# A change to a kernel

A Trainium2 kernel in raw Bass. Each change is traced through the code before it is run; then its result is given, and at the end why.

## The reference

~~~python
import numpy as np
import jax
import jax.numpy as jnp
def _softmax(x, axis=-1):
    return jax.nn.softmax(x, axis=axis)
def _gelu(x):
    return jax.nn.gelu(x, approximate=True)
def _silu(x):
    return jax.nn.silu(x)
def _sigmoid(x):
    return jax.nn.sigmoid(x)
def _layernorm(x, axis=-1, eps=1e-05):
    m = jnp.mean(x, axis=axis, keepdims=True)
    v = jnp.var(x, axis=axis, keepdims=True)
    return (x - m) / jnp.sqrt(v + eps)
def _scatter_add(tgt, idx, src, axis=0):
    return tgt.at[idx].add(src)
def _segment_sum(src, seg, n):
    return jax.ops.segment_sum(src, seg, n)
kernel_name = 'mk_adj_resnorm_d1_adj_r2_59599d'
def setup_inputs(seed: int=0):
    np.random.seed(seed)
    _w = jnp.asarray
    def _rec_inputs():
        import jax
        import jax.numpy as jnp
        _gk = jax.random.key(seed)
        x = -0.0002928 + 1 * jax.random.normal(jax.random.fold_in(_gk, 1), (4096, 256), jnp.float32)
        _a = jax.random.bernoulli(jax.random.fold_in(_gk, 2), 0.000488281, (4096, 4096))
        adj = _a.astype(jnp.int32)
        return (x, adj)
    x, adj = _rec_inputs()
    def _L0_gnn_setup():
        import jax, jax.numpy as jnp
        import numpy as np
        EPS = 1e-08
        key = jax.random.key(seed)
        k1, k2, k3 = jax.random.split(key, 3)
        N, IN_DIM, OUT_DIM = (4096, 256, 256)
        h = jax.random.normal(k1, (N, IN_DIM), dtype=jnp.float32)
        adj = jax.random.randint(k2, (N, N), 0, 2, dtype=jnp.int32)
        W = jax.random.normal(k3, (OUT_DIM, IN_DIM), dtype=jnp.float32) * (1.0 / np.sqrt(IN_DIM))
        return {'h': h, 'adj': adj, 'W': W}
    _L0_gnn_all = _L0_gnn_setup()
    _L0_gnn_in = {k: v for k, v in _L0_gnn_all.items() if k in ('W',)}
    del _L0_gnn_all
    return {'x': x, 'adj': adj, 'L0_gnn_W': _L0_gnn_in['W']}
def reference(x, adj, L0_gnn_W):
    import jax
    import jax.numpy as jnp
    def _L0_gnn_ref(h, adj, W):
        import jax, jax.numpy as jnp
        import numpy as np
        EPS = 1e-08
        Wh = h @ W.T
        N = Wh.shape[0]
        norms = jnp.linalg.norm(Wh, axis=1, keepdims=True)
        sim = Wh @ Wh.T / (norms * norms.T + EPS)
        mask = (adj > 0) | jnp.eye(N, dtype=bool)
        sim_masked = jnp.where(mask, sim, -jnp.inf)
        alpha = jax.nn.softmax(sim_masked, axis=1)
        return alpha @ Wh
    x = _layernorm(x + _L0_gnn_ref(x, adj, L0_gnn_W), axis=-1)
    return x
_drawn_inputs = setup_inputs
def setup_inputs(seed=0):
    import zlib
    import numpy as np
    out = dict(_drawn_inputs(seed))
    spreads = {}
    factors = {}
    for name, (base, spread) in spreads.items():
        noise = np.random.default_rng([zlib.crc32(name.encode()), seed]).standard_normal(out[name].shape)
        drawn = base * np.exp(spread * noise) if base else spread * noise
        out[name] = jnp.asarray(drawn.astype(out[name].dtype))
    for name, factor in factors.items():
        out[name] = (out[name] * factor).astype(out[name].dtype)
    return out
~~~

## The kernel

This version passes the check below. Parts that the changes do not touch are left out, as marked.

~~~python
from contextlib import ExitStack
import concourse.bass as bass
from concourse import mybir
ALU = mybir.AluOpType
ACT = mybir.ActivationFunctionType
AX = mybir.AxisListType
F32 = mybir.dt.float32
BF16 = mybir.dt.bfloat16
I32 = mybir.dt.int32
U32 = mybir.dt.uint32
P = 128
SIM_EPS = 1e-8
LN_EPS = 1e-5
TINY = 1e-30
WORDS = 256
BITS = 16
LO = 256.0
EXP_BITS = 0x7F800000
EXP_SHIFT = -256 * 135
KW = 16
KEYS = 3 * KW
DIRECT = 2
CH = DIRECT + 1
I_CODE, I_KEY, I_OFF, I_NORM, I_ROW = 0, KEYS, 2 * KEYS, 2 * KEYS + 1, 2 * KEYS + 2
INFO = 2 * KEYS + 3
E_NORM, E_ROW = 2, 3
NA = 4
QA = 3072
NT = 4
GR = 8
BATCHES = [(t, 4) for t in range(0, 28, 4)] + [(28, 2), (30, 2)]
PROJ = [20, 6, 6]
ROWS = 4
AFTER = {"pack": 1, "find": 1, "gather": 6, "product": 7, "dot": 8, "exp": 8, "mask": 9, "spread": 10, "sum": 11,
         "total": 11, "square": 12, "moments": 12, "var": 13, "shift": 14, "out": 15}
OC_V = 14
LISTS = [
    [[], ["p0"], ["r1", "mn"], ["p1", "sm"], ["r2", "d0", "p2", "d1"], ["r3", "lt"], ["v16", "v32"], ["rank"], ["code"], []],
    [[], ["offc", "end"], ["ge"], ["R"], [], [], ["einf", "s1"], ["hit"], ["hk"], ["red", "sh", "i0"]],
    [["li", "J"], [], [], [], [], [], [], [], [], []],
]
LIST_OPS = [op for part in LISTS for group in part for op in group]
def wait(eng, s, v):
    if not isinstance(v, int) or v > 0:
        eng.wait_ge(s, v)
def gnn_layer(nc, x, turned_x, adj, adj_own, turned_w, out):
    N, D = x.shape
    T = N // P
    K = D // P
    XC = 4
    XT = T // XC
    NC = 4
    CT = T // NC
    ROW = D + 2
    NB = len(BATCHES)
# ... lines 56 to 58 left out
    wh_rows = nc.dram_tensor("wh_rows", (N, ROW), F32, kind="Internal").ap()
    wh_t = wh_rows.rearrange("(p t) d -> p t d", p=P)
    batch_of = {}
    for b, (t0, nb) in enumerate(BATCHES):
        for j in range(nb):
            batch_of[t0 + j] = b
    last = [t0 + nb - 1 for t0, nb in BATCHES]
    SLOTS = T + AFTER["out"]
    def tiles(s, stage):
        return [t for t in range(T) if t + AFTER[stage] == s]
    def pairs(s, stage):
        return [t - 1 for t in range(1, T, 2) if t + AFTER[stage] == s]
    def batches(s, slot):
        return [b for b in range(NB) if last[b] + 1 + slot == s]
    def listed(b, op):
        return len(LIST_OPS) * b + LIST_OPS.index(op) + 1
    with ExitStack() as ctx:
        def sb(name, shape, dt=F32):
            return ctx.enter_context(nc.sbuf_tensor(name, shape, dt))
        def ps(name, shape, dt=F32):
            return ctx.enter_context(nc.psum_tensor(name, shape, dt))
        def sem(name):
            return ctx.enter_context(nc.semaphore(name))
# ... lines 82 to 94 left out
        X = sb("X", [P, T, D])
        Wh = sb("Wh", [P, T, ROW])
# ... lines 97 to 100 left out
        WT = sb("WT", [P, K, D])
        adjb = sb("adjb", [P, NA, N], I32)
        mask = sb("mask", [P, 2, N], BF16)
# ... lines 104 to 108 left out
        Kd = sb("Kd", [P, T, CH])
        below = sb("below", [P, NT, KW])
        valid = sb("valid", [P, T, KEYS], BF16)
        rank = sb("rank", [P, NT, KEYS])
        ends = sb("ends", [P, T])
        GE = sb("GE", [P, NT, P], BF16)
        R = sb("R", [P, 3, NT, P])
        slot1 = sb("slot1", [P, NT])
        hit = sb("hit", [P, NT, KEYS])
        key_e = sb("key_e", [P, NT, CH], I32)
        key_i = sb("key_i", [P, NT, CH], I32)
        key_l = sb("key_l", [P, NT, CH], I32)
        J = sb("J", [P, T, CH], I32)
        einf = sb("einf", [P, T, 4])
        G = sb("G", [P, GR, CH, ROW])
        junk = sb("junk", [P, 2, D])
        junk_a = sb("junk_a", [P, 2, D], BF16)
        dot = sb("dot", [P, T, CH])
        nn = sb("nn", [P, 2, CH])
# ... lines 128 to 134 left out
        dsq = sb("dsq", [P, T])
        ve = sb("ve", [P, T])
        nm = sb("nm", [P, T])
        lnv = sb("lnv", [P, T])
        rstd = sb("rstd", [P, T])
# ... lines 140 to 142 left out
        a_ps = [ps(f"a_ps{i}", [P, 512]) for i in range(2)]
        out_ps = [ps(f"out_ps{i}", [P, 512]) for i in range(2)]
# ... lines 145 to 154 left out
        wh_done = sem("wh_done")
# ... lines 156 to 168 left out
        find_s = sem("find_s")
        list_s = sem("list_s")
        norm_in = sem("norm_in")
        off_done = sem("off_done")
        info_done = sem("info_done")
        gathered = [sem(f"gathered{i}") for i in range(GR)]
        a_done = sem("a_done")
        dot_s = sem("dot_s")
        pair_s = sem("pair_s")
        exp_s = sem("exp_s")
        mask_s = sem("mask_s")
        diag_s = sem("diag_s")
        o_ready = sem("o_ready")
        o_set = sem("o_set")
        out_done = sem("out_done")
        u_s = sem("u_s")
        bn_s = sem("bn_s")
        mv_s = sem("mv_s")
        dsq_s = sem("dsq_s")
# ... lines 188 to 190 left out
        shift_s = sem("shift_s")
        yo_ready = sem("yo_ready")
# ... lines 193 to 197 left out
        CH_ = 512
        NCH = N // CH_
        B = CH_ // P
# ... lines 201 to 208 left out
        sm = sb("sm", [P, 4])
# ... lines 210 to 238 left out
        def overflowed(eng):
            eng.wait_ge(flag_ready, 1)
            return eng.value_load(flag[0:1, 0:1], min_val=0, max_val=1) > 0
        def wait_alone(eng, e, s, v):
            if not isinstance(v, int) or v > 0:
                eng.wait_ge(s, v)
                if not isinstance(v, int):
                    eng.sem_inc(passed[e], 1)
        def projected(s):
            lo = sum(PROJ[:s])
            return range(lo, lo + PROJ[s]) if s < len(PROJ) else range(0)
        def turned(s):
            return range(2 * (s - ROWS), 2 * (s - ROWS) + 1) if 0 <= s - ROWS < T // 2 else range(0)
        block = ctx.enter_context(nc.Block())
        @block.sync
        def _(sp):
            sp.dma_start(WT[:], turned_w).then_inc(w_loaded, 16)
            for q in range(XC):
                sp.dma_start(X[:, q * XT:q * XT + XT, :], turned_x[:, q * XT:q * XT + XT, :]).then_inc(x_loaded[q], 16)
            for i in range(NA):
                sp.dma_start(adjb[:, i, :], adj_t[:, i, :]).then_inc(adj_loaded[i], 16)
            for s in range(SLOTS):
                t = s + NA
                if t < T:
                    wait(sp, cmp_a, t - NA + 1)
                    wait(sp, cmp_v, t - NA + 1)
                    sp.dma_start(adjb[:, t % NA, :], adj_t[:, t, :]).then_inc(adj_loaded[t % NA], 16)
                for t in tiles(s, "out"):
                    wait(sp, yo_ready, t + 1)
                    sp.dma_start(out_t[:, t, :], X[:, t, :]).then_inc(stored, 16)
            sp.wait_ge(stored, 16 * T)
            with sp.If(overflowed(sp)):
                def tile(t):
                    wait(sp, tile_free, t + 1)
                    sp.dma_start(adj_row, adj_t[:, bass.ds(t, 1), :]).then_inc(row_loaded, 16)
                    sp.dma_start(x_d, x_t[:, bass.ds(t, 1), :]).then_inc(row_loaded, 16)
                    wait(sp, out_ready, t + 1)
                    sp.dma_start(out_t[:, bass.ds(t, 1), :], y_d).then_inc(tile_stored, 16)
                    wait(sp, tile_stored, 16 * t + 16)
                    sp.sem_inc(tile_free, 1)
                tile(0)
                with sp.Fori(1, T) as t:
                    tile(t)
        @block.gpsimd
        def _(pool):
# ... lines 284 to 324 left out
            for k in range(2):
                last = pool.tensor_copy(einf[:, :, k], Wh[:, :, D + 1])
            last.then_inc(einf_set, 1)
            pool.wait_ge(pool_c, 9)
            def norms(b):
                t0, nb = BATCHES[b]
                wait(pool, info_done, b - 1)
                pool.tensor_copy(info[:, b % 2, 0:nb, I_NORM], Wh[:, t0:t0 + nb, D + 1]).then_inc(norm_in, 1)
            norms(0)
            norms(1)
            pool.wait_ge(rows_stored, 16 * NC)
            for s in range(SLOTS):
                for t in [t for t in tiles(s, "spread") if t < OC_V]:
                    wait(pool, exp_s, t // 2 + 1)
                    wait(pool, list_s, listed(batch_of[t], "einf"))
                    wait(pool, out_done, t - 1)
                    pool.tensor_scalar(Oc[:, t % 2, :], row1_no[:], einf[:, t, E_ROW:E_ROW + 1], we[:, t, 2:3],
                                       ALU.is_equal, ALU.mult).then_inc(o_ready, 1)
                for t in tiles(s, "gather"):
                    b, g = batch_of[t], t % GR
                    wait(pool, list_s, listed(b, "J"))
                    if t == BATCHES[b][0] and b + 2 < NB:
                        norms(b + 2)
                    wait(pool, out_done, t - GR + 1)
                    for c in range(CH):
                        pool.indirect_dma_start(
                            out=G[:, g, c, :], out_offset=None, in_=wh_rows,
                            in_offset=bass.IndirectOffsetOnAxis(ap=J[:, t, c:c + 1].bitcast(U32), axis=0),
                            bounds_check=N - 1, oob_is_err=False).then_inc(gathered[g], 16)
        @block.tensor
        def _(pe):
            pe.wait_ge(const_done, 1)
            pe.wait_ge(w_loaded, 16)
            def project(t):
                if t % XT == 0:
                    wait(pe, x_loaded[t // XT], 16)
                wait(pe, wh_kept, t - 1)
                for k in range(K):
                    last = pe.matmul(out_ps[t % 2][:, 0:D], X[:, t, k * P:k * P + P], WT[:, k, :],
                                     start=k == 0, stop=k == K - 1)
                last.then_inc(wh_done, 1)
            def offsets(b):
                nb = BATCHES[b][1]
                wait(pe, list_s, listed(b, "rank"))
                pe.matmul(off_ps[:, 0:nb], tri[:], rank[:, 0:nb, KEYS - 1], start=True, stop=True).then_inc(off_done, 1)
            def select(b):
                t0, nb = BATCHES[b]
                wait(pe, list_s, listed(b, "R"))
                wait(pe, norm_in, b + 1)
                if b > 0:
                    wait(pe, list_s, listed(b - 1, "hk"))
                for j in range(nb):
                    last = pe.matmul(info_ps[:, j, :], R[:, b % 3, j, :], info[:, b % 2, j, :], start=True, stop=True)
                last.then_inc(info_done, 1)
            def sums(s):
                for t in tiles(s, "sum"):
                    g, o = t % GR, out_ps[t % 2][:, 0:D + 1]
                    wait(pe, diag_s, 3 * t + 3)
                    wait(pe, wh_kept, T)
                    wait(pe, u_s, t - 1)
                    wait(pe, dsq_s, t - 1)
                    pe.matmul(o, dg[:, t % 2, 2, :], Wh[:, t, 0:D + 1], start=True, stop=False)
                    for c in range(DIRECT):
                        pe.matmul(o, dg[:, t % 2, c, :], G[:, g, c, 0:D + 1], start=False, stop=False)
                    wait(pe, o_ready if t < OC_V else o_set, t + 1 if t < OC_V else t - OC_V + 1)
                    pe.matmul(o, Oc[:, t % 2, :], G[:, g, 2, 0:D + 1], start=False, stop=True).then_inc(out_done, 1)
            def rowed(t):
                wait(pe, x_kept, t // 2)
                for j in range(2):
                    for k in range(K):
                        last = pe.transpose(x_ps[:, j * D + k * P:j * D + k * P + P], X[:, t + j, k * P:k * P + P], ident[:])
                last.then_inc(x_rowed, 1)
            for s in range(SLOTS):
                for t in projected(s):
                    project(t)
                for t in tiles(s, "pack"):
                    if t == 0:
                        pe.wait_ge(const_done, 2)
                        pe.wait_ge(bits_done, 1)
                    wait(pe, cmp_a, t + 1)
                    wait(pe, cmp_v, t + 1)
                    wait(pe, find_s, t - 1)
                    for q in range(BITS):
                        pe.matmul(pack_ps[t % 2][:, 0:WORDS], bit_w[:, q, :], mask[:, t % 2, q * WORDS:q * WORDS + WORDS],
                                  start=q == 0, stop=False)
                    pe.matmul(pack_ps[t % 2][:, 0:WORDS], ones_b[:], bias_rows[:], start=False, stop=True).then_inc(packed, 1)
                for b in batches(s, 1):
                    offsets(b)
                sums(s)
                for t in tiles(s, "product"):
                    b = batch_of[t]
                    j = t - BATCHES[b][0]
                    wait(pe, list_s, listed(b, "R"))
                    wait(pe, dot_s, 3 * (t - 1))
                    pe.matmul(a_ps[t % 2][:, 0:D], R[:, b % 3, j, :], Wh[:, t, 0:D], start=True, stop=True).then_inc(a_done, 1)
                for b in batches(s, 1):
                    select(b)
                for t in turned(s):
                    rowed(t)
            pe.wait_ge(flag_s, 3)
            pe.matmul(off_ps[:, 0:1], ones[:], flag_f[:, 2:3], start=True, stop=True).then_inc(flag_ps, 1)
            with pe.If(overflowed(pe)):
                def tile(t):
                    wait(pe, lw_turning, t + 1)
                    wait(pe, WhT_kept, t)
                    for k in range(K):
                        last = pe.transpose(turn_ps[:, k * P:k * P + P], lw[:, k * P:k * P + P], ident[:])
                    last.then_inc(lw_turned, 1)
                    wait(pe, diag_ready, t + 1)
                    wait(pe, nrow_kept, t)
                    pe.matmul(nrow_ps[:, 0:P], ones[:], diag, start=True, stop=True).then_inc(nrow_done, 1)
# ... lines 436 to 438 left out
                def tile(t):
                    q = t * NCH
                    wait(pe, lw_ready, t + 1)
                    for c in range(NCH):
                        wait(pe, sim_ready, q + c)
                        for k in range(K):
                            last = pe.matmul(s_ps[:], lw[:, k * P:k * P + P], WhT[:, k, c * CH_:c * CH_ + CH_],
                                             start=k == 0, stop=k == K - 1)
                        last.then_inc(s_done, 1)
                        wait(pe, p_ready, q + c + 1)
                        wait(pe, pT_ready, q + c)
                        for b in range(B):
                            last = pe.transpose(pT_ps[:, b * P:b * P + P], pr[:, b * P:b * P + P], ident[:])
                        last.then_inc(pT_done, 1)
                        wait(pe, pT_ready, q + c + 1)
                        for b in range(B):
                            last = pe.matmul(pv_ps[:, 0:D + 1], pT[:, b * P:b * P + P], Wh[:, c * B + b, 0:D + 1],
                                             start=c == 0 and b == 0, stop=c == NCH - 1 and b == B - 1)
                        last.then_inc(pv_done, 1)
# ... lines 458 to 461 left out
        def _(act):
# ... lines 463 to 465 left out
            def square(t):
                wait(act, wh_kept, t + 1)
                wait(act, nsq_s, t - 1)
                act.activation(junk_a[:, t % 2, :], Wh[:, t, 0:D], ACT.Square, accum_out=nsq[:, t:t + 1]).then_inc(nsq_s, 1)
                if t % CT == CT - 1:
                    wait(act, nsq_s, t + 1)
                    act.activation(Wh[:, t - CT + 1:t + 1, D + 1], nsq[:, t - CT + 1:t + 1], ACT.Sqrt).then_inc(norm_kept, 1)
            def compare(t, h):
                lo = h * QA // 2
                if h == 0:
                    wait(act, adj_loaded[t % NA], 16 * (t // NA) + 16)
                    wait(act, packed, t - 1)
                part = act.activation(mask[:, t % 2, lo:lo + QA // 2], adjb[:, t % NA, lo:lo + QA // 2], ACT.Sign,
                                      bias=neg_half[:, 0:1])
                if h == 1:
                    part.then_inc(cmp_a, 1)
            for s in range(SLOTS):
# ... lines 483 to 491 left out
                    compare(s, 1)
                for t in some[cut + 2:]:
                    square(t)
                for t in tiles(s, "square"):
                    wait(act, u_s, t + 1)
                    act.activation(dsq[:, t:t + 1], out_ps[t % 2][:, D:D + 1], ACT.Square, scale=LN_EPS ** 0.5).then_inc(dsq_s, 1)
                if s == len(PROJ):
                    act.preload_act_table_set("natural_log_exp_and_others")
                    act.wait_ge(self_s, 4)
                    act.activation(self_t[:], self_t[:], ACT.Exp).then_inc(self_e, 1)
                for t in tiles(s, "spread"):
                    wait(act, mask_s, t // 2 + 1)
                    wait(act, out_done, t - 1)
                    wait(act, self_s, 6)
                    for c in range(CH):
                        weight = wm[:, t, c:c + 1] if c < DIRECT else wself[:, t:t + 1]
                        act.activation(dg[:, t % 2, c, :], ident[:], ACT.Copy, scale=weight).then_inc(diag_s, 1)
                for t in tiles(s, "out"):
                    wait(act, shift_s, t // 2 + 1)
                    act.activation(X[:, t, :], X[:, t, :], ACT.Identity, scale=rstd[:, t:t + 1],
                                   bias=nm[:, t:t + 1]).then_inc(yo_ready, 1)
                for t in pairs(s, "exp"):
                    wait(act, pair_s, 4 * (t // 2) + 4)
                    act.activation(we[:, t:t + 2, :], sim[:, t:t + 2, :], ACT.Exp).then_inc(exp_s, 1)
                for t in turned(s):
                    wait(act, x_rowed, t // 2 + 1)
                    act.activation(X[:, t:t + 2, :], x_ps[:].rearrange("p (j d) -> p j d", j=2), ACT.Copy).then_inc(x_kept, 1)
                for t in pairs(s, "var"):
                    wait(act, var_s, t // 2 + 1)
                    act.activation(lnv[:, t:t + 2], ve[:, t:t + 2], ACT.Ln).then_inc(ln_s, 1)
                    wait(act, ln_s, t // 2 + 1)
                    act.activation(rstd[:, t:t + 2], lnv[:, t:t + 2], ACT.Exp, scale=-0.5).then_inc(rstd_s, 1)
            with act.If(overflowed(act)):
                def tile(t):
                    wait(act, lw_turned, t)
                    act.activation(lw, Wh[:, bass.ds(t, 1), 0:D].rearrange("p a d -> p (a d)"), ACT.Copy).then_inc(lw_turning, 1)
                    wait(act, lw_turned, t + 1)
                    act.activation(WhT[:, :, bass.ds(t * P, P)], turn_ps[:, 0:D].rearrange("p (k c) -> p k c", k=K),
                                   ACT.Copy).then_inc(WhT_kept, 1)
# ... lines 531 to 536 left out
                def tile(t):
                    q = t * NCH
                    wait(act, tile_free, t + 1)
                    act.activation(lw.rearrange("p (k c) -> p k c", k=K), WhT[:, :, bass.ds(t * P, P)], ACT.Copy).then_inc(lw_ready, 1)
                    for c in range(NCH):
                        wait(act, sim_ready, q + c + 1)
                        wait(act, p_ready, q + c)
                        act.activation(ex, sim_d, ACT.Exp).then_inc(ex_ready, 1)
                        wait(act, pT_done, q + c + 1)
                        wait(act, pv_done, q + c)
                        act.activation(pT, pT_ps[:], ACT.Copy).then_inc(pT_ready, 1)
                    wait(act, fin, 6 * t + 5)
                    act.activation(sm[:, 0:1], mv[:, 0, 1:2], ACT.Ln, bias=ln_eps[:, 0:1]).then_inc(lnv_d, 1)
                    wait(act, lnv_d, t + 1)
                    act.activation(sm[:, 1:2], sm[:, 0:1], ACT.Exp, scale=-0.5).then_inc(rstd_d, 1)
                    wait(act, fin, 6 * t + 6)
                    act.activation(y_d, u_d[1], ACT.Identity, scale=sm[:, 1:2], bias=sm[:, 2:3]).then_inc(out_ready, 1)
# ... lines 554 to 557 left out
        def _(dve):
# ... lines 559 to 563 left out
            def kept(t):
                wait(dve, wh_done, t + 1)
                dve.tensor_copy(Wh[:, t, 0:D], out_ps[t % 2][:, 0:D]).then_inc(wh_kept, 1)
            def self_weights():
                norm = Wh[:, :, D + 1]
                dve.wait_ge(norm_kept, NC)
                dve.tensor_tensor(self_t[:], norm, norm, ALU.mult).then_inc(self_s, 1)
                dve.wait_ge(self_s, 1)
                dve.tensor_scalar(self_t[:], self_t[:], SIM_EPS, None, ALU.add).then_inc(self_s, 1)
                dve.wait_ge(self_s, 2)
                dve.reciprocal(self_t[:], self_t[:]).then_inc(self_s, 1)
                dve.wait_ge(self_s, 3)
                dve.tensor_tensor(self_t[:], nsq[:], self_t[:], ALU.mult).then_inc(self_s, 1)
                dve.wait_ge(diag_loaded, 16)
                dve.wait_ge(self_e, 1)
                dve.scalar_tensor_tensor(out=wself[:], in0=adj_d[:], scalar=0.0, in1=self_t[:], op0=ALU.is_le,
                                         op1=ALU.mult).then_inc(self_s, 1)
                dve.wait_ge(self_s, 5)
                dve.tensor_scalar(wself[:], wself[:], TINY, None, ALU.max).then_inc(self_s, 1)
            def find(t, h):
                b = batch_of[t]
                j = t - BATCHES[b][0]
                if h == 0:
                    wait(dve, packed, t + 1)
                    wait(dve, info_done, b - 1)
                last = dve.max(info[:, b % 2, j, I_KEY + 8 * h:I_KEY + 8 * h + 8], pack_ps[t % 2][:, P * h:P * h + P])
                if h == 1:
                    last.then_inc(find_s, 1)
            def lists(b, op):
# ... lines 593 to 595 left out
                def level(k):
                    return own[:, :, I_KEY + k * KW:I_KEY + k * KW + KW]
                def after(name):
                    wait(dve, list_s, listed(b, name))
                def done(ins):
                    ins.then_inc(list_s, 1)
                def highest(k):
                    done(dve.tensor_scalar(key_p[:, 0:nb, :], level(k).bitcast(I32), EXP_BITS, None, ALU.bitwise_and))
                def without(k, to):
                    done(dve.tensor_tensor(to, level(k), key_p[:, 0:nb, :].bitcast(F32), ALU.subtract))
                if op == "p0":
                    wait(dve, find_s, t1)
                    highest(0)
                if op == "r1":
                    after("p0")
                    without(0, level(1))
                if op == "mn":
                    done(dve.tensor_tensor(dmin[:, 0:nb], own[:, :, I_KEY], own[:, :, I_KEY + 8], ALU.min))
                if op == "p1":
                    after("r1")
                    highest(1)
# ... lines 617 to 619 left out
                    after("p1")
                    without(1, level(2))
                if op == "d0":
                    done(dve.tensor_tensor(Kd[:, t0:t1, 0], own[:, :, I_KEY], own[:, :, I_KEY + 8], ALU.max))
                if op == "p2":
                    after("r2")
                    highest(2)
# ... lines 627 to 681 left out
                if op == "red":
                    after("hk")
                    done(dve.tensor_reduce(Kd[:, t0:t1, 2], hit[:, 0:nb, :], AX.X, ALU.add))
                if op == "sh":
                    after("red")
                    done(dve.tensor_scalar(key_e[:, 0:nb, :], Kd[:, t0:t1, :].bitcast(I32), 23, None, ALU.logical_shift_right))
                if op == "i0":
                    done(dve.tensor_copy(key_i[:, 0:nb, :], Kd[:, t0:t1, :]))
                if op == "li":
                    after("i0")
                    done(dve.tensor_scalar(key_l[:, 0:nb, :], key_i[:, 0:nb, :], 255, EXP_SHIFT, ALU.bitwise_and, ALU.bitwise_or))
                if op == "J":
                    after("li")
                    done(dve.scalar_tensor_tensor(out=J[:, t0:t1, :], in0=key_e[:, 0:nb, :], scalar=256.0, in1=key_l[:, 0:nb, :],
                                                  op0=ALU.mult, op1=ALU.add))
            def compare(t):
                wait(dve, adj_loaded[t % NA], 16 * (t // NA) + 16)
                wait(dve, packed, t - 1)
                dve.tensor_scalar(mask[:, t % 2, QA:N], adjb[:, t % NA, QA:N], 0.0, 0.5, ALU.is_gt, ALU.subtract).then_inc(cmp_v, 1)
            def product(t, c):
                own = Wh[:, t, 0:D] if c < DIRECT else a_ps[t % 2][:, 0:D]
                if c == 0:
                    wait(dve, gathered[t % GR], 48 * (t // GR + 1))
                if c == DIRECT:
                    wait(dve, a_done, t + 1)
                wait(dve, dot_s, 3 * t + c - 1)
                dve.tensor_tensor_reduce(junk[:, (3 * t + c) % 2, :], G[:, t % GR, c, 0:D], own, 1.0, 0.0, ALU.mult, ALU.add,
                                         dot[:, t, c:c + 1]).then_inc(dot_s, 1)
            def alike(t, step):
                p = t // 2
                if step == 0:
                    wait(dve, list_s, listed(batch_of[t + 1], "einf"))
                    wait(dve, einf_set, 1)
                    dve.tensor_tensor(nn[:], G[:, t % GR:t % GR + 2, :, D + 1], einf[:, t:t + 2, 0:CH], ALU.mult).then_inc(pair_s, 1)
                if step == 1:
                    wait(dve, pair_s, 4 * p + 1)
                    dve.tensor_scalar(nn[:], nn[:], SIM_EPS, None, ALU.add).then_inc(pair_s, 1)
                if step == 2:
                    wait(dve, pair_s, 4 * p + 2)
                    dve.reciprocal(nn[:], nn[:]).then_inc(pair_s, 1)
                if step == 3:
                    wait(dve, pair_s, 4 * p + 3)
                    wait(dve, dot_s, 3 * t + 6)
                    dve.tensor_tensor(sim[:, t:t + 2, :], dot[:, t:t + 2, :], nn[:], ALU.mult).then_inc(pair_s, 1)
            def masked(t):
                wait(dve, exp_s, t // 2 + 1)
                dve.scalar_tensor_tensor(out=wm[:, t:t + 2, :], in0=Kd[:, t:t + 2, 0:DIRECT], scalar=LO,
                                         in1=we[:, t:t + 2, 0:DIRECT], op0=ALU.is_ge, op1=ALU.mult).then_inc(mask_s, 1)
            def spread(t):
                wait(dve, list_s, listed(batch_of[t], "einf"))
                wait(dve, out_done, t - 1)
                dve.tensor_scalar(Oc[:, t % 2, :], row1_no[:], einf[:, t, E_ROW:E_ROW + 1], we[:, t, 2:3],
                                  ALU.is_equal, ALU.mult).then_inc(o_set, 1)
            def moments(t, step):
                if step == 0:
                    wait(dve, out_done, t + 1)
                    wait(dve, x_kept, t // 2 + 1)
                    dve.scalar_tensor_tensor(out=X[:, t, :], in0=X[:, t, :], scalar=out_ps[t % 2][:, D:D + 1],
                                             in1=out_ps[t % 2][:, 0:D], op0=ALU.mult, op1=ALU.add).then_inc(u_s, 1)
                if step == 1:
                    wait(dve, u_s, t + 1)
                    dve.bn_stats(st[:, t % 2, :], X[:, t, :]).then_inc(bn_s, 1)
                if step == 2:
                    wait(dve, bn_s, t + 1)
                    dve.bn_aggr(mv[:, t, :], st[:, t % 2, :]).then_inc(mv_s, 1)
            def variance(t):
                wait(dve, mv_s, t + 2)
                wait(dve, dsq_s, t + 2)
                dve.tensor_tensor(ve[:, t:t + 2], mv[:, t:t + 2, 1], dsq[:, t:t + 2], ALU.add).then_inc(var_s, 1)
            def shift(t):
                wait(dve, rstd_s, t // 2 + 1)
                dve.scalar_tensor_tensor(out=nm[:, t:t + 2], in0=mv[:, t:t + 2, 0], scalar=-1.0, in1=rstd[:, t:t + 2],
                                         op0=ALU.mult, op1=ALU.mult).then_inc(shift_s, 1)
            def slot(s):
                def place(k):
                    for at in range(len(LISTS)):
                        for b in batches(s, at):
                            for op in LISTS[at][k]:
                                lists(b, op)
                def products(c):
                    for t in tiles(s, "dot"):
                        product(t, c)
                def likes(step):
                    for t in pairs(s, "dot"):
                        alike(t, step)
                for t in projected(s):
                    kept(t)
                if s == len(PROJ):
                    self_weights()
                for t in pairs(s, "mask"):
                    masked(t)
                for t in pairs(s, "shift"):
                    shift(t)
                place(0)
                for t in tiles(s, "find"):
                    find(t, 0)
                    find(t, 1)
                place(1)
                for t in tiles(s, "spread"):
                    if t >= OC_V:
                        spread(t)
                place(2)
                for t in tiles(s, "moments"):
                    moments(t, 1)
                place(3)
                if s < T:
                    compare(s)
                place(4)
                products(0)
                likes(0)
                products(1)
                likes(1)
                for t in pairs(s, "var"):
                    variance(t)
                place(5)
                place(6)
                products(2)
                likes(2)
                place(7)
                likes(3)
                place(8)
                for t in tiles(s, "total"):
                    moments(t, 0)
                place(9)
                for t in tiles(s, "moments"):
                    moments(t, 2)
            for s in range(SLOTS):
                slot(s)
            dve.tensor_reduce(flag_f[:, 0:1], valid[:, :, 7:KW:8], AX.XY, ALU.max)
# ... lines 811 to 820 left out
                def tile(t):
                    wait(dve, nrow_done, t)
                    dve.tensor_scalar(diag, ident[:], Wh[:, bass.ds(t, 1), D + 1:D + 2].rearrange("p a b -> p (a b)"),
                                      None, ALU.mult).then_inc(diag_ready, 1)
                    wait(dve, nrow_done, t + 1)
                    dve.tensor_copy(norm_row[:, bass.ds(t * P, P)], nrow_ps[:, 0:P]).then_inc(nrow_kept, 1)
# ... lines 827 to 871 left out
_INS = ["x", "turned_x", "adj", "adj_own", "turned_w"]
def kernel(**inputs):
# ... lines 874 to 889 left out
    for name in _INS:
        a = _np.ascontiguousarray(laid[name])
        arrays[f"in_{name}"] = a
        args.append(nc.dram_tensor(f"in_{name}", a.shape, _mybir.dt.from_np(a.dtype), kind="ExternalInput").ap())
    o = nc.dram_tensor("out_0", inputs["x"].shape, _mybir.dt.float32, kind="ExternalOutput").ap()
# ... lines 895 to 898 left out
~~~

## The check

Each version is built for the chip and then run in the instruction-level simulator with its race detector on. The run must end, and the outputs must be finite and agree with the reference within bounds. A version can fail by a data race, a semaphore race, a deadlock, NaN or inf, wrong values, a read of memory that it has not written, or a refusal by the build. The simulator fills memory that was never written with NaN and refuses most reads of bytes that still belong to an earlier tile.

## Change 1, to the kernel above

~~~diff
--- before.py
+++ after.py
@@ -31,13 +31,15 @@
 BATCHES = [(t, 4) for t in range(0, 28, 4)] + [(28, 2), (30, 2)]
 PROJ = [20, 6, 6]
 ROWS = 4
-AFTER = {"pack": 1, "find": 1, "gather": 6, "product": 7, "dot": 8, "exp": 8, "mask": 9, "spread": 10, "sum": 11,
-         "total": 11, "square": 12, "moments": 12, "var": 13, "shift": 14, "out": 15}
+AFTER = {"pack": 0, "find": 0, "gather": 5, "compact": 6, "product": 7, "dot": 6, "norm": 7, "last": 8, "mask": 8,
+         "exp": 8, "one_hot": 10, "one_hot_v": 9, "spread": 10, "sum": 11, "total": 11, "square": 11, "moments": 12,
+         "var": 12, "log": 13, "shift": 14, "out": 15}
 OC_V = 14
 LISTS = [
-    [[], ["p0"], ["r1", "mn"], ["p1", "sm"], ["r2", "d0", "p2", "d1"], ["r3", "lt"], ["v16", "v32"], ["rank"], ["code"], []],
-    [[], ["offc", "end"], ["ge"], ["R"], [], [], ["einf", "s1"], ["hit"], ["hk"], ["red", "sh", "i0"]],
-    [["li", "J"], [], [], [], [], [], [], [], [], []],
+    [[], [], [], [], [], [], [], [], ["mn", "sm"], ["p0", "r1", "d0", "d1", "p1"]],
+    [["r2"], [], ["own_sh", "own_i0", "p2"], ["r3", "lt", "own_li"], ["v16", "v32"], ["own_J", "rank"], ["code"],
+     ["offc", "end"], [], ["ge"]],
+    [["R"], [], [], [], ["einf", "s1"], [], ["hit", "hk"], ["red", "sh", "i0", "li", "J"], [], []],
 ]
 LIST_OPS = [op for part in LISTS for group in part for op in group]
 def wait(eng, s, v):
@@ -69,7 +71,7 @@
     def pairs(s, stage):
         return [t - 1 for t in range(1, T, 2) if t + AFTER[stage] == s]
     def batches(s, slot):
-        return [b for b in range(NB) if last[b] + 1 + slot == s]
+        return [b for b in range(NB) if last[b] + slot == s]
     def listed(b, op):
         return len(LIST_OPS) * b + LIST_OPS.index(op) + 1
     with ExitStack() as ctx:
@@ -121,7 +123,8 @@
         J = sb("J", [P, T, CH], I32)
         einf = sb("einf", [P, T, 4])
         G = sb("G", [P, GR, CH, ROW])
-        junk = sb("junk", [P, 2, D])
+        junk = WT
+        junk_c = sb("junk_c", [P, D])
         junk_a = sb("junk_a", [P, 2, D], BF16)
         dot = sb("dot", [P, T, CH])
         nn = sb("nn", [P, 2, CH])
@@ -172,8 +175,10 @@
         off_done = sem("off_done")
         info_done = sem("info_done")
         gathered = [sem(f"gathered{i}") for i in range(GR)]
+        compacted = [sem(f"compacted{i}") for i in range(GR)]
         a_done = sem("a_done")
         dot_s = sem("dot_s")
+        last_s = sem("last_s")
         pair_s = sem("pair_s")
         exp_s = sem("exp_s")
         mask_s = sem("mask_s")
@@ -333,24 +338,29 @@
             norms(0)
             norms(1)
             pool.wait_ge(rows_stored, 16 * NC)
+            def gather(t, c, landed):
+                pool.indirect_dma_start(
+                    out=G[:, t % GR, c, :], out_offset=None, in_=wh_rows,
+                    in_offset=bass.IndirectOffsetOnAxis(ap=J[:, t, c:c + 1].bitcast(U32), axis=0),
+                    bounds_check=N - 1, oob_is_err=False).then_inc(landed, 16)
             for s in range(SLOTS):
-                for t in [t for t in tiles(s, "spread") if t < OC_V]:
+                for t in tiles(s, "gather"):
+                    wait(pool, list_s, listed(batch_of[t], "own_J"))
+                    wait(pool, out_done, t - GR + 1)
+                    for c in range(DIRECT):
+                        gather(t, c, gathered[t % GR])
+                for t in tiles(s, "compact"):
+                    b = batch_of[t]
+                    wait(pool, list_s, listed(b, "J"))
+                    if t == BATCHES[b][0] and b + 2 < NB:
+                        norms(b + 2)
+                    gather(t, DIRECT, compacted[t % GR])
+                for t in [t for t in tiles(s, "one_hot") if t < OC_V]:
                     wait(pool, exp_s, t // 2 + 1)
                     wait(pool, list_s, listed(batch_of[t], "einf"))
                     wait(pool, out_done, t - 1)
                     pool.tensor_scalar(Oc[:, t % 2, :], row1_no[:], einf[:, t, E_ROW:E_ROW + 1], we[:, t, 2:3],
                                        ALU.is_equal, ALU.mult).then_inc(o_ready, 1)
-                for t in tiles(s, "gather"):
-                    b, g = batch_of[t], t % GR
-                    wait(pool, list_s, listed(b, "J"))
-                    if t == BATCHES[b][0] and b + 2 < NB:
-                        norms(b + 2)
-                    wait(pool, out_done, t - GR + 1)
-                    for c in range(CH):
-                        pool.indirect_dma_start(
-                            out=G[:, g, c, :], out_offset=None, in_=wh_rows,
-                            in_offset=bass.IndirectOffsetOnAxis(ap=J[:, t, c:c + 1].bitcast(U32), axis=0),
-                            bounds_check=N - 1, oob_is_err=False).then_inc(gathered[g], 16)
         @block.tensor
         def _(pe):
             pe.wait_ge(const_done, 1)
@@ -397,6 +407,19 @@
             for s in range(SLOTS):
                 for t in projected(s):
                     project(t)
+                for b in batches(s, 2):
+                    offsets(b)
+                sums(s)
+                for t in tiles(s, "product"):
+                    b = batch_of[t]
+                    j = t - BATCHES[b][0]
+                    wait(pe, list_s, listed(b, "R"))
+                    wait(pe, last_s, t - 1)
+                    pe.matmul(a_ps[t % 2][:, 0:D], R[:, b % 3, j, :], Wh[:, t, 0:D], start=True, stop=True).then_inc(a_done, 1)
+                for t in turned(s):
+                    rowed(t)
+                for b in batches(s, 2):
+                    select(b)
                 for t in tiles(s, "pack"):
                     if t == 0:
                         pe.wait_ge(const_done, 2)
@@ -408,19 +431,6 @@
                         pe.matmul(pack_ps[t % 2][:, 0:WORDS], bit_w[:, q, :], mask[:, t % 2, q * WORDS:q * WORDS + WORDS],
                                   start=q == 0, stop=False)
                     pe.matmul(pack_ps[t % 2][:, 0:WORDS], ones_b[:], bias_rows[:], start=False, stop=True).then_inc(packed, 1)
-                for b in batches(s, 1):
-                    offsets(b)
-                sums(s)
-                for t in tiles(s, "product"):
-                    b = batch_of[t]
-                    j = t - BATCHES[b][0]
-                    wait(pe, list_s, listed(b, "R"))
-                    wait(pe, dot_s, 3 * (t - 1))
-                    pe.matmul(a_ps[t % 2][:, 0:D], R[:, b % 3, j, :], Wh[:, t, 0:D], start=True, stop=True).then_inc(a_done, 1)
-                for b in batches(s, 1):
-                    select(b)
-                for t in turned(s):
-                    rowed(t)
             pe.wait_ge(flag_s, 3)
             pe.matmul(off_ps[:, 0:1], ones[:], flag_f[:, 2:3], start=True, stop=True).then_inc(flag_ps, 1)
             with pe.If(overflowed(pe)):
@@ -492,9 +502,6 @@
                     compare(s, 1)
                 for t in some[cut + 2:]:
                     square(t)
-                for t in tiles(s, "square"):
-                    wait(act, u_s, t + 1)
-                    act.activation(dsq[:, t:t + 1], out_ps[t % 2][:, D:D + 1], ACT.Square, scale=LN_EPS ** 0.5).then_inc(dsq_s, 1)
                 if s == len(PROJ):
                     act.preload_act_table_set("natural_log_exp_and_others")
                     act.wait_ge(self_s, 4)
@@ -506,21 +513,24 @@
                     for c in range(CH):
                         weight = wm[:, t, c:c + 1] if c < DIRECT else wself[:, t:t + 1]
                         act.activation(dg[:, t % 2, c, :], ident[:], ACT.Copy, scale=weight).then_inc(diag_s, 1)
-                for t in tiles(s, "out"):
-                    wait(act, shift_s, t // 2 + 1)
-                    act.activation(X[:, t, :], X[:, t, :], ACT.Identity, scale=rstd[:, t:t + 1],
-                                   bias=nm[:, t:t + 1]).then_inc(yo_ready, 1)
                 for t in pairs(s, "exp"):
                     wait(act, pair_s, 4 * (t // 2) + 4)
                     act.activation(we[:, t:t + 2, :], sim[:, t:t + 2, :], ACT.Exp).then_inc(exp_s, 1)
                 for t in turned(s):
                     wait(act, x_rowed, t // 2 + 1)
                     act.activation(X[:, t:t + 2, :], x_ps[:].rearrange("p (j d) -> p j d", j=2), ACT.Copy).then_inc(x_kept, 1)
-                for t in pairs(s, "var"):
+                for t in pairs(s, "log"):
                     wait(act, var_s, t // 2 + 1)
                     act.activation(lnv[:, t:t + 2], ve[:, t:t + 2], ACT.Ln).then_inc(ln_s, 1)
                     wait(act, ln_s, t // 2 + 1)
                     act.activation(rstd[:, t:t + 2], lnv[:, t:t + 2], ACT.Exp, scale=-0.5).then_inc(rstd_s, 1)
+                for t in tiles(s, "out"):
+                    wait(act, shift_s, t // 2 + 1)
+                    act.activation(X[:, t, :], X[:, t, :], ACT.Identity, scale=rstd[:, t:t + 1],
+                                   bias=nm[:, t:t + 1]).then_inc(yo_ready, 1)
+                for t in tiles(s, "square"):
+                    wait(act, u_s, t + 1)
+                    act.activation(dsq[:, t:t + 1], out_ps[t % 2][:, D:D + 1], ACT.Square, scale=LN_EPS ** 0.5).then_inc(dsq_s, 1)
             with act.If(overflowed(act)):
                 def tile(t):
                     wait(act, lw_turned, t)
@@ -603,6 +613,16 @@
                     done(dve.tensor_scalar(key_p[:, 0:nb, :], level(k).bitcast(I32), EXP_BITS, None, ALU.bitwise_and))
                 def without(k, to):
                     done(dve.tensor_tensor(to, level(k), key_p[:, 0:nb, :].bitcast(F32), ALU.subtract))
+                own_c, edge_c = slice(0, DIRECT), slice(DIRECT, CH)
+                def shifted(c):
+                    done(dve.tensor_scalar(key_e[:, 0:nb, c], Kd[:, t0:t1, c].bitcast(I32), 23, None, ALU.logical_shift_right))
+                def whole(c):
+                    done(dve.tensor_copy(key_i[:, 0:nb, c], Kd[:, t0:t1, c]))
+                def labelled(c):
+                    done(dve.tensor_scalar(key_l[:, 0:nb, c], key_i[:, 0:nb, c], 255, EXP_SHIFT, ALU.bitwise_and, ALU.bitwise_or))
+                def indexed(c):
+                    done(dve.scalar_tensor_tensor(out=J[:, t0:t1, c], in0=key_e[:, 0:nb, c], scalar=256.0,
+                                                  in1=key_l[:, 0:nb, c], op0=ALU.mult, op1=ALU.add))
                 if op == "p0":
                     wait(dve, find_s, t1)
                     highest(0)
@@ -610,6 +630,7 @@
                     after("p0")
                     without(0, level(1))
                 if op == "mn":
+                    wait(dve, find_s, t1)
                     done(dve.tensor_tensor(dmin[:, 0:nb], own[:, :, I_KEY], own[:, :, I_KEY + 8], ALU.min))
                 if op == "p1":
                     after("r1")
@@ -620,6 +641,7 @@
                     after("p1")
                     without(1, level(2))
                 if op == "d0":
+                    after("sm")
                     done(dve.tensor_tensor(Kd[:, t0:t1, 0], own[:, :, I_KEY], own[:, :, I_KEY + 8], ALU.max))
                 if op == "p2":
                     after("r2")
@@ -682,36 +704,52 @@
                 if op == "red":
                     after("hk")
                     done(dve.tensor_reduce(Kd[:, t0:t1, 2], hit[:, 0:nb, :], AX.X, ALU.add))
+                if op == "own_sh":
+                    after("d1")
+                    shifted(own_c)
+                if op == "own_i0":
+                    whole(own_c)
+                if op == "own_li":
+                    after("own_i0")
+                    labelled(own_c)
+                if op == "own_J":
+                    after("own_li")
+                    indexed(own_c)
                 if op == "sh":
                     after("red")
-                    done(dve.tensor_scalar(key_e[:, 0:nb, :], Kd[:, t0:t1, :].bitcast(I32), 23, None, ALU.logical_shift_right))
+                    shifted(edge_c)
                 if op == "i0":
-                    done(dve.tensor_copy(key_i[:, 0:nb, :], Kd[:, t0:t1, :]))
+                    whole(edge_c)
                 if op == "li":
                     after("i0")
-                    done(dve.tensor_scalar(key_l[:, 0:nb, :], key_i[:, 0:nb, :], 255, EXP_SHIFT, ALU.bitwise_and, ALU.bitwise_or))
+                    labelled(edge_c)
                 if op == "J":
                     after("li")
-                    done(dve.scalar_tensor_tensor(out=J[:, t0:t1, :], in0=key_e[:, 0:nb, :], scalar=256.0, in1=key_l[:, 0:nb, :],
-                                                  op0=ALU.mult, op1=ALU.add))
+                    indexed(edge_c)
             def compare(t):
                 wait(dve, adj_loaded[t % NA], 16 * (t // NA) + 16)
                 wait(dve, packed, t - 1)
                 dve.tensor_scalar(mask[:, t % 2, QA:N], adjb[:, t % NA, QA:N], 0.0, 0.5, ALU.is_gt, ALU.subtract).then_inc(cmp_v, 1)
             def product(t, c):
-                own = Wh[:, t, 0:D] if c < DIRECT else a_ps[t % 2][:, 0:D]
                 if c == 0:
-                    wait(dve, gathered[t % GR], 48 * (t // GR + 1))
-                if c == DIRECT:
-                    wait(dve, a_done, t + 1)
-                wait(dve, dot_s, 3 * t + c - 1)
-                dve.tensor_tensor_reduce(junk[:, (3 * t + c) % 2, :], G[:, t % GR, c, 0:D], own, 1.0, 0.0, ALU.mult, ALU.add,
+                    wait(dve, gathered[t % GR], 16 * DIRECT * (t // GR + 1))
+                wait(dve, wh_done, T)
+                wait(dve, dot_s, DIRECT * (t - 1) + c + 1)
+                dve.tensor_tensor_reduce(junk[:, c, :], G[:, t % GR, c, 0:D], Wh[:, t, 0:D], 1.0, 0.0, ALU.mult, ALU.add,
                                          dot[:, t, c:c + 1]).then_inc(dot_s, 1)
+            def compact_product(t):
+                wait(dve, compacted[t % GR], 16 * (t // GR + 1))
+                wait(dve, a_done, t + 1)
+                wait(dve, last_s, t)
+                dve.tensor_tensor_reduce(junk_c[:], G[:, t % GR, DIRECT, 0:D], a_ps[t % 2][:, 0:D], 1.0, 0.0, ALU.mult, ALU.add,
+                                         dot[:, t, DIRECT:CH]).then_inc(last_s, 1)
             def alike(t, step):
                 p = t // 2
                 if step == 0:
                     wait(dve, list_s, listed(batch_of[t + 1], "einf"))
                     wait(dve, einf_set, 1)
+                    for k in range(2):
+                        wait(dve, compacted[(t + k) % GR], 16 * ((t + k) // GR + 1))
                     dve.tensor_tensor(nn[:], G[:, t % GR:t % GR + 2, :, D + 1], einf[:, t:t + 2, 0:CH], ALU.mult).then_inc(pair_s, 1)
                 if step == 1:
                     wait(dve, pair_s, 4 * p + 1)
@@ -721,7 +759,8 @@
                     dve.reciprocal(nn[:], nn[:]).then_inc(pair_s, 1)
                 if step == 3:
                     wait(dve, pair_s, 4 * p + 3)
-                    wait(dve, dot_s, 3 * t + 6)
+                    wait(dve, dot_s, DIRECT * (t + 2))
+                    wait(dve, last_s, t + 2)
                     dve.tensor_tensor(sim[:, t:t + 2, :], dot[:, t:t + 2, :], nn[:], ALU.mult).then_inc(pair_s, 1)
             def masked(t):
                 wait(dve, exp_s, t // 2 + 1)
@@ -758,53 +797,54 @@
                         for b in batches(s, at):
                             for op in LISTS[at][k]:
                                 lists(b, op)
-                def products(c):
-                    for t in tiles(s, "dot"):
-                        product(t, c)
-                def likes(step):
-                    for t in pairs(s, "dot"):
-                        alike(t, step)
                 for t in projected(s):
                     kept(t)
                 if s == len(PROJ):
                     self_weights()
+                place(0)
+                for t in pairs(s, "last"):
+                    alike(t, 1)
+                for t in pairs(s, "shift"):
+                    shift(t)
+                place(1)
+                if s < T:
+                    compare(s)
+                place(2)
+                for t in tiles(s, "last"):
+                    compact_product(t)
+                place(3)
+                for t in pairs(s, "last"):
+                    alike(t, 2)
+                for t in tiles(s, "moments"):
+                    moments(t, 1)
+                for t in pairs(s, "last"):
+                    alike(t, 3)
+                for t in tiles(s, "total"):
+                    moments(t, 0)
+                place(4)
+                place(5)
+                for t in tiles(s, "dot"):
+                    product(t, 0)
+                for t in tiles(s, "moments"):
+                    moments(t, 2)
                 for t in pairs(s, "mask"):
                     masked(t)
-                for t in pairs(s, "shift"):
-                    shift(t)
-                place(0)
+                place(6)
+                for t in tiles(s, "dot"):
+                    product(t, 1)
+                for t in pairs(s, "norm"):
+                    alike(t, 0)
                 for t in tiles(s, "find"):
                     find(t, 0)
                     find(t, 1)
-                place(1)
-                for t in tiles(s, "spread"):
+                place(7)
+                place(8)
+                for t in tiles(s, "one_hot_v"):
                     if t >= OC_V:
                         spread(t)
-                place(2)
-                for t in tiles(s, "moments"):
-                    moments(t, 1)
-                place(3)
-                if s < T:
-                    compare(s)
-                place(4)
-                products(0)
-                likes(0)
-                products(1)
-                likes(1)
+                place(9)
                 for t in pairs(s, "var"):
                     variance(t)
-                place(5)
-                place(6)
-                products(2)
-                likes(2)
-                place(7)
-                likes(3)
-                place(8)
-                for t in tiles(s, "total"):
-                    moments(t, 0)
-                place(9)
-                for t in tiles(s, "moments"):
-                    moments(t, 2)
             for s in range(SLOTS):
                 slot(s)
             dve.tensor_reduce(flag_f[:, 0:1], valid[:, :, 7:KW:8], AX.XY, ALU.max)
~~~

### Trace

1. Hunks in order.
   - `AFTER`, `LISTS` and `batches` are re-timed. `junk` becomes `WT`, and `junk_c` is new.
   - Semaphores `compacted[8]` and `last_s` are added.
   - Pool splits the three gathers into 2 at "gather" and 1 at "compact". The PE slot moves offsets, sums, product, `rowed` and select ahead of pack. ACT moves "square" last and adds "log".
   - DVE splits the key chain into `own_*` (J columns 0:2) and `sh/i0/li/J` (column 2), and splits `product` and `compact_product`. `slot` is reordered.

2. Does `list_s` still count in issue order? `listed(b, op)` assumes all of batch b's operations come before those of b+1. With four-tile batches `last` is 4 apart and the parts run in slots last, last+1, last+2, so they are disjoint. Batch 6 has last = 27, and the short batches have last = 29, 31. In slot 29, part 2 of batch 6 meets part 0 of batch 7. Part 2 is filled only at k = 0, 4, 6, 7 and part 0 only at k = 8, 9. `place(k)` rises through the slot, so batch 6 finishes first. Slot 31 has the same pattern. The counts hold.

3. Is `junk = WT` safe? `WT` is `[P, K, D]` with K = 2, F32, the old shape, and is defined earlier. Its reader is `project`, which increments `wh_done` on each final matmul. `product` has `wait(dve, wh_done, T)`, so all 32 are complete, and the PE had waited for `w_loaded`. For write after write, product(t,0) waits dot_s >= 2t-1, exactly product(t-1,0). product(t,1) waits 2t, exactly product(t-1,1). `junk_c` is guarded by `last_s >= t`. Aliases of `junk` or `WT` in the fallback path lie in left-out lines.

4. Gather semaphores: tile t adds 32 to `gathered[t % 8]`, and product waits 16*2*(t//8+1): 32 for t=0, 64 for t=8, 128 for t=31. `compacted` gets 16 per tile and is waited at 16, 32, and so on. Two DMAs of one tile share a semaphore, but the full total is awaited, which is the only value the Trainium skill's DMA page accepts as landed. The next use, tile t+8, sits behind `out_done >= t+1`.

5. Is slot g overwritten too soon? The compact gather has no `out_done` wait of its own, but Pool executed `wait(pool, out_done, t - GR + 1)` one slot earlier. sums(t-8) waited `diag_s`, which followed `mask_s`, `exp_s` and `pair_s`; step 3 of `alike` waited both `dot_s` and `last_s`. Every reader of the old G is therefore finished.

6. `alike` step 0 for pair t0 runs in slot t0+8. It reads column D+1 of all three channels of two tiles. The direct channels were waited by product(t0,0) in slot t0+6 and product(t0+1,0) in slot t0+7. The compact channel is waited by the added loop. Steps 1 to 3 run in slot t0+9, where compact_product(t0+1) precedes step 3. `nn` is rewritten in slot t0+10, after masked(t0) had waited `exp_s`, so its last reader is done. Step 3 waits 2(t0+2) on `dot_s` and t0+2 on `last_s`; both totals match.

7. Gather inputs: own_J(b) is in slot last+1 and gather(t0) in slot last+2 for four tiles. J(b) is in slot last+2, compact(t0) in last+3. For the two-tile batches the margins are larger. `own_sh` waits d1 and `own_i0` follows it; `sh` waits red and `i0` follows it. Columns 0:2 and 2 of `key_e`, `key_i`, `key_l` are disjoint.

8. Does the PE order make a cycle? `offc` sits in DVE slot last+1, while `offsets` is in PE slot last+2. PE finishes slot last+1 at pack(last+1), which needs compares from slot last+1; DVE issued its share at `compare(s)`, before place(7). PE then reaches `offsets`, whose `rank` came from place(5). No edge returns to `offc`.

9. `einf` at place(4) of slot last+2 needs select(b) in the same PE slot. Before select, sums(s-11) needs ACT and Pool results of slots up to s-1, product(s-7) needs compact_product(s-9) in slot s-1, and `rowed` needs `x_kept` from ACT slot s-1. Select itself needs R at place(0), hk(b-1), and norms: norms(8) is issued in Pool slot 30, select(8) in slot 33. All are available.

10. `find(s)` waits pack(s) in the same slot. pack(0) now runs in slot 0 and needs `cmp_a`, `cmp_v` and `bits_done`. Kept tiles 0..19 and compare(0) precede find(0) on DVE. The producer of `bits_done` is left out. The former pack(0) preceded the last projections, so the producer cannot need them.

11. ACT: exp in slot t0+9 waits step 3 of that DVE slot, and masked waits exp later in it. DVE before step 3 waits nothing on that ACT slot. `square(t)` in slot t+11 waits `u_s` of that slot. variance in t0+13 has square(t0+1) from t0+12 and moments(t0+1,2) issued earlier in the slot. Log is in t0+14, shift and out in t0+15; the last out is slot 46 of 47.

12. One-hot: DVE spread(t) in slot t+9 reads `we`. For even t, masked of the same slot already waited `exp_s`; odd t is a slot later. spread(14) waits out_done 13, so sums(12), the last reader of Pool's Oc[:,0], is done.

13. PSUM: `a_ps[t%2]` is rewritten after `last_s >= t-1`, which is compact_product(t-2). `out_ps` keeps `u_s` and `dsq_s`. offsets(b) waits rank(b), issued after hk(b-1), so even if `off_ps` and `info_ps` share a bank, no DVE read of the older info overlaps. R(8), slot 33, replaces R(5), whose last product (tile 23) was awaited in slot 31.

14. Info ring: find(30) in slot 30 waits info_done 7, which is select(6) in PE slot 29; that completes.

15. Hidden waits: `d1` followed `r2/p2` before. `d0` now has `after("sm")`, issued just ahead of d1, and `mn` gained its find wait. `hit` and `hk` are now adjacent; the `hk` body is left out. Formerly only `likes(3)` stood between them, and that spacing never ordered them.

16. Space falls: 2 KiB is removed and 1 KiB added. Nine semaphores are added. No fault was found. The riskiest new access is the DVE write into `WT`, closed by `wait(dve, wh_done, T)`. The remaining doubt lies in the left-out list bodies and aliases. The forecast is a pass.

Verdict before the run: it passes the check (chance of passing: 82 in 100).

### Result

The version passed the check.

## Why change 1 passed

A near version deadlocked:

~~~text
DeadlockException: Deadlock detected!
simulate(): machine quiescent with 33 timeline(s) still parked — deadlock:
  core 0 I-2395: parked on SemWait { wait: SyncWait { sync_type: semaphore, id: 112, ant_name: Some("wh_kept"), wait_mode: sem_ge_imm, wait_value: Some(21), wait_reg: None }, receive_overhead_ns: 4 }
  core 0 I-309: parked on SemWait { wait: SyncWait { sync_type: semaphore, id: 114, ant_name: Some("norm_kept"), wait_mode: sem_ge_imm, wait_value: Some(3), wait_reg: None }, receive_overhead_ns: 8 }
[cut]
~~~

From that version to this one:

~~~diff
--- before.py
+++ after.py
@@ -32,5 +32,5 @@
 PROJ = [20, 6, 6]
 ROWS = 4
-AFTER = {"pack": 1, "find": 0, "gather": 5, "compact": 6, "product": 7, "dot": 6, "norm": 7, "last": 8, "mask": 8,
+AFTER = {"pack": 0, "find": 0, "gather": 5, "compact": 6, "product": 7, "dot": 6, "norm": 7, "last": 8, "mask": 8,
          "exp": 8, "one_hot": 10, "one_hot_v": 9, "spread": 10, "sum": 11, "total": 11, "square": 11, "moments": 12,
          "var": 12, "log": 13, "shift": 14, "out": 15}
@@ -408,15 +408,4 @@
                 for t in projected(s):
                     project(t)
-                for t in tiles(s, "pack"):
-                    if t == 0:
-                        pe.wait_ge(const_done, 2)
-                        pe.wait_ge(bits_done, 1)
-                    wait(pe, cmp_a, t + 1)
-                    wait(pe, cmp_v, t + 1)
-                    wait(pe, find_s, t - 1)
-                    for q in range(BITS):
-                        pe.matmul(pack_ps[t % 2][:, 0:WORDS], bit_w[:, q, :], mask[:, t % 2, q * WORDS:q * WORDS + WORDS],
-                                  start=q == 0, stop=False)
-                    pe.matmul(pack_ps[t % 2][:, 0:WORDS], ones_b[:], bias_rows[:], start=False, stop=True).then_inc(packed, 1)
                 for b in batches(s, 2):
                     offsets(b)
@@ -432,4 +421,15 @@
                 for b in batches(s, 2):
                     select(b)
+                for t in tiles(s, "pack"):
+                    if t == 0:
+                        pe.wait_ge(const_done, 2)
+                        pe.wait_ge(bits_done, 1)
+                    wait(pe, cmp_a, t + 1)
+                    wait(pe, cmp_v, t + 1)
+                    wait(pe, find_s, t - 1)
+                    for q in range(BITS):
+                        pe.matmul(pack_ps[t % 2][:, 0:WORDS], bit_w[:, q, :], mask[:, t % 2, q * WORDS:q * WORDS + WORDS],
+                                  start=q == 0, stop=False)
+                    pe.matmul(pack_ps[t % 2][:, 0:WORDS], ones_b[:], bias_rows[:], start=False, stop=True).then_inc(packed, 1)
             pe.wait_ge(flag_s, 3)
             pe.matmul(off_ps[:, 0:1], ones[:], flag_f[:, 2:3], start=True, stop=True).then_inc(flag_ps, 1)
~~~

The change puts `find(t, 0)` and `find(t, 1)` in DVE slot t, behind `wait(dve, packed, t + 1)`. The most easily broken edge is therefore slot 0, and the entry `"pack": 0` in `AFTER` keeps it right. The PE projects tiles 0 to 19, which DVE keeps. DVE then issues `compare(0)`, and pack(0) follows in the same PE slot, before any tile that DVE keeps in slot 1.

The near version had `"pack": 1` beside `"find": 0`. DVE in slot 0 keeps 20 tiles and then needs `packed` at 1. The PE reaches pack(0) only after projecting tiles 20 to 25. `wait(pe, wh_kept, t - 1)` lets tiles 20 and 21 pass, but tile 22 needs 21, which `kept(20)` in DVE slot 1 would give.

The message's `wh_kept` at 21 is likely project(22) or ACT's `square(20)`, since both ask for 21. `norm_kept` at 3 needs the square of tile 23, so that waiter is downstream. The `packed` wait itself is not in the printed part.

The rule comes from the code: each engine runs its slots in order, so a wait must not need a step queued behind its own dependents. Moving pack behind select does not break this cycle; that order with `"pack": 1` was not run.

On a chip. No chip run of this version is shown, and a pass in the simulator leaves that open.

The trace in hindsight. The forecast was right. Step 10 decided it: "`find(s)` waits pack(s) in the same slot", with kept tiles 0..19 and compare(0) ahead of find(0). Step 8 carries the same reasoning to `offsets`. 

Step 10 rested partly on the left-out producer of `bits_done`. Its argument covers only tiles 26 to 31, while the new pack(0) also precedes tiles 20 to 25. The pass settles that in the simulator. Steps 3 and 15 also left doubts in unseen lines: aliases of `WT`, and the `hk` body. The run showed no fault there. Step 16 ranked the write into `WT` as riskiest; the near run shows the pack and find slots were the tighter place.

To carry over. When a slot table moves a consumer earlier, run the first slots by hand for both engines. Check that its producer is issued before any instruction that waits on work queued behind that consumer.
